# A change to a kernel

A Trainium2 kernel in raw Bass. Each change is traced through the code before it is run; then its result is given, and at the end why.

## The inputs

From the reference program:

~~~python
kernel_name = 'mk_gnn_preln_d4_gnn_r32_5a5eee'
~~~

The reference program's inputs, by name, type and shape:

~~~text
x: float32 [50000, 128]
src: int32 [50000]
dst: int32 [50000]
edge_weight: float32 [50000]
L0_gnn_W1: float32 [128, 128]
L0_gnn_b1: float32 [128]
L0_gnn_W2: float32 [128, 128]
L0_gnn_b2: float32 [128]
L1_gnn_W: float32 [128, 256]
L1_gnn_b: float32 [128]
L2_gnn_W_self1: float32 [128, 256]
L2_gnn_W_neigh1: float32 [128, 256]
L2_gnn_b1: float32 [256]
L2_gnn_W_self2: float32 [256, 128]
L2_gnn_W_neigh2: float32 [256, 128]
L2_gnn_b2: float32 [128]
L3_gnn_We1: float32 [257, 128]
L3_gnn_be1: float32 [128]
L3_gnn_We2: float32 [128, 128]
L3_gnn_be2: float32 [128]
L3_gnn_Wu1: float32 [256, 128]
L3_gnn_bu1: float32 [128]
L3_gnn_Wu2: float32 [128, 128]
L3_gnn_bu2: float32 [128]
L3_gnn_gamma: float32 [128]
L3_gnn_beta: float32 [128]
~~~

## The kernel

This version passes the check below. Parts that the changes do not touch are left out, as marked.

~~~python
from contextlib import ExitStack
import concourse.bass as bass
from concourse import mybir
F32 = mybir.dt.float32
F16 = mybir.dt.float16
I32 = mybir.dt.int32
ALU = mybir.AluOpType
ACT = mybir.ActivationFunctionType
ds = bass.ds
P = 128
NODES = 50000
EDGES = 50000
BLOCKS = 392
TILES = 392
NP = BLOCKS * P
PAD_NODE = NP - 1
STEPS = TILES + BLOCKS - 1
US = 27
SPINS = STEPS // US
SUMS = 9
LAPS = STEPS // SUMS
RING = 14
CH = 7
CHUNKS = TILES // CH
NLOADS = 23
TABW = [512, STEPS + 2 - 512, 512, STEPS + 2 - 512, TILES]
LEAD = 2
WS = STEPS + LEAD
Q4 = 4
BC = BLOCKS // Q4
GROUPS = BLOCKS // Q4
TURNS = GROUPS // 2
EPS = 1e-5
CREDIT = 9
assert SPINS * US == STEPS and NP >= NODES and CHUNKS % 2 == 0
class Chain:
    def __init__(self, eng, sem):
        self.eng, self.sem, self.done, self.i, self.k, self.per = eng, sem, 0, None, 0, 0
    def turn(self, i, per, first=0):
        self.i, self.k, self.per, self.first = i, 0, per, first
    def over(self, n):
        assert self.k == self.per, (self.k, self.per)
        self.done += (n - self.first) * self.per
        self.i = None
    def link(self, ins):
        ins.then_inc(self.sem, 1)
        if self.i is None:
            self.done += 1
            self.eng.wait_ge(self.sem, self.done)
        else:
            self.k += 1
            self.eng.wait_ge(self.sem, self.i * self.per + (self.done - self.first * self.per + self.k))
def staggered(eng, parts, chain=None, links=0):
    most = max(lag for lag, _ in parts)
    first = max(1, (most + 1) // 2)
    for n in range(2 * first):
        for lag, do in parts:
            if n >= lag:
                do(*divmod(n - lag, 2))
    with eng.Fori(first, TURNS) as i:
        if chain:
            chain.turn(i, 2 * links, first)
# ... lines 63 to 72 left out
def program(nc, a, out):
    with ExitStack() as ctx:
        def sb(name, shape, dt=F32):
            return ctx.enter_context(nc.sbuf_tensor(name, shape, dt))
        def sem(name):
            return ctx.enter_context(nc.semaphore(name))
        def pair(name):
            return [sem(f"{name}{k}") for k in range(2)]
        def dram(name, shape, dt=F32):
            return nc.dram_tensor(name, shape, dt).ap()
        edges = dram("edges_by_block", [NP, 4], I32)
        x_pad = dram("x_pad", [NP, P])
        agg = dram("agg", [BLOCKS + STEPS, P, P])
        tabs = [dram("table_a", [NP, P]), dram("table_b", [NP, P])]
        q_tab = dram("table_dst", [NP, P])
# ... lines 88 to 91 left out
        def rows(t, g):
            return t.rearrange("(g j p) d -> g p j d", j=Q4, p=P)[g]
        def sums(g):
            return agg.rearrange("b f n -> f b n")[:, ds(g * Q4, Q4), :]
        ident = sb("ident", [P, P]); ones = sb("ones", [P, P]); zero = sb("zero", [P, P])
        iota_i = sb("iota_i", [P, WS], I32); iota_f = sb("iota_f", [P, WS])
        iota_h = sb("iota_h", [P, BLOCKS], F16)
        upper = sb("upper", [P, P]); upper_h = sb("upper_h", [P, P], F16)
        lower_h = sb("lower_h", [P, P], F16); ones_h = sb("ones_h", [P, P], F16)
        zero_h = sb("zero_h", [P, P], F16)
        part_i = sb("part_i", [P, 1], I32); part_f = sb("part_f", [P, 1])
        src_o = sb("src_o", [P, TILES], I32); dst_o = sb("dst_o", [P, TILES], I32)
        ew_o = sb("ew_o", [P, TILES])
        cut_i = sb("cut_i", [P, TILES], I32)
        slo = sb("slo", [P, TILES]); shi = sb("shi", [P, TILES])
        dlo = sb("dlo", [P, TILES]); dhi = sb("dhi", [P, TILES + 1])
        oh_lo = sb("oh_lo", [P, 4, P], F16); oh_hi = sb("oh_hi", [P, 4, BLOCKS], F16)
        oh_bk = sb("oh_bk", [P, CH, BLOCKS], F16)
        junk = sb("junk", [P, 2, BLOCKS])
        deg = sb("deg", [P, BLOCKS]); nsrc = sb("nsrc", [P, BLOCKS])
        ndst = sb("ndst", [P, BLOCKS]); rdeg = sb("rdeg", [P, BLOCKS])
        cnt = sb("cnt", [BC, Q4]); cum = sb("cum", [BC, Q4]); before = sb("before", [BC, Q4])
        before_i = sb("before_i", [BC, Q4], I32); first = sb("first", [BC, Q4])
        start = sb("start", [BC, Q4]); diag = sb("diag", [BC, Q4, BC]); blk = sb("blk", [BC, Q4])
        ge = sb("ge", [BC, 512])
        b_row = sb("b_row", [P, WS]); keep = sb("keep", [P, WS]); t_row = sb("t_row", [1, WS])
        dest_f = sb("dest_f", [1, WS]); ls_row = sb("ls_row", [1, TILES])
        tab_t = sb("tab_t", [1, WS], I32); tab_dest = sb("tab_dest", [1, WS], I32)
        tab_last = sb("tab_last", [1, TILES], I32)
        posf = sb("posf", [P, 2 * CH])
        pos_i = [sb(f"pos_i{k}", [P, CH], I32) for k in range(2)]
        pack = [sb(f"pack{k}", [P, CH, 4], I32) for k in range(2)]
        e_in = sb("e_in", [BC, Q4, P * 4], I32); e_f = sb("e_f", [BC, P])
        srcT = sb("srcT", [P, TILES], I32); dstT = sb("dstT", [P, TILES], I32)
        dstF = sb("dstF", [P, TILES]); ewT = sb("ewT", [P, TILES])
        dstrel = sb("dstrel", [P, WS])
        six = [sb(f"six{k}", [P, CH], I32) for k in range(2)]
        dix = [sb(f"dix{k}", [P, CH], I32) for k in range(2)]
        M = sb("M", [P, RING, P]); GE = sb("GE", [P, RING, P])
        OH = sb("OH", [P, 3, P]); ACC = sb("ACC", [P, SUMS, P])
        w1 = sb("w1", [P, P]); w2 = sb("w2", [P, P])
        wl = sb("wl", [P, 2 * P]); wlT = sb("wlT", [P, 2, P])
        ws1 = sb("ws1", [P, 2 * P]); wn1 = sb("wn1", [P, 2 * P])
        w42 = sb("w42", [P, 2, 2, P])
        we1 = sb("we1", [P, 2, P]); we2 = sb("we2", [P, P])
        wu1 = sb("wu1", [P, 2, P]); wu2 = sb("wu2", [P, P])
        linb = sb("linb", [1, P])
        b1col = sb("b1col", [P, 2]); bu1col = sb("bu1col", [P, 1])
        b1bc = sb("b1bc", [P, P]); b2bc = sb("b2bc", [P, P]); we1c = sb("we1c", [P, P])
        gam = sb("gam", [P, P]); bet = sb("bet", [P, P])
        gam4 = sb("gam4", [P, 512]); bet4 = sb("bet4", [P, 512]); b2x4 = sb("b2x4", [P, 512])
        sb2x4 = sb("sb2x4", [P, 512]); be1x4 = sb("be1x4", [P, 512]); bu2x4 = sb("bu2x4", [P, 512])
        sb2bc = sb("sb2bc", [P, P]); be1bc = sb("be1bc", [P, P]); bu2bc = sb("bu2bc", [P, P])
        be2col = sb("be2col", [P, 1]); we2T = sb("we2T", [P, P]); wm = sb("wm", [P, P]); cm = sb("cm", [1, P])
        XS = sb("XS", [P, 2, 512])
        IN = sb("IN", [P, 2, 512]); XB = sb("XB", [P, 2, 512]); HB = sb("HB", [P, 2, 512])
        HT = sb("HT", [P, 2, 512]); Z = sb("Z", [P, 2, 512]); HO = sb("HO", [P, 2, 512])
        T1 = sb("T1", [P, 2, 512]); T2 = sb("T2", [P, 2, 512]); RB = sb("RB", [P, 2, 512])
        OB = sb("OB", [P, 2, 512]); AG = sb("AG", [P, 2, 512])
        MV = sb("MV", [P, 2, Q4, 2]); ST = sb("ST", [P, 2, Q4, 6])
        SC = sb("SC", [P, 2, Q4]); BI = sb("BI", [P, 2, Q4]); VE = sb("VE", [P, 2, Q4]); NM = sb("NM", [P, 2, Q4])
        mhalf = sb("mhalf", [P, BLOCKS])
        ps = [ctx.enter_context(nc.psum_tensor(f"ps{k}", [P, 512], F32)) for k in range(8)]
        def q(t):
            return t.rearrange("p (j d) -> p j d", j=Q4)
        s_const = sem("consts_made"); s_cv = sem("consts_cast"); s_load = sem("edges_loaded")
        s_pad = sem("padding_set"); s_w = sem("weights_loaded"); s_xp = sem("x_padded")
        s_w42 = sem("w_transposed"); s_split = sem("ids_split")
        s_oh = sem("hist_onehots"); s_hist = sem("hist_columns"); s_hz = sem("hist_cleared")
        s_deg = sem("degrees_read"); s_cnt = sem("block_counts"); s_cntc = sem("block_counts_read")
        s_cum = sem("before_counts"); s_deg1 = sem("degrees_clamped"); s_pow = sem("norms_made"); s_tabm = sem("table_products"); s_tabr = sem("table_reads")
        s_ge = sem("table_masks")
        s_diag = sem("diag_made"); s_base = sem("rank_bases"); s_rk = sem("rank_onehots")
        s_rank = sem("rank_products"); s_rr = sem("rank_reads"); s_pack = pair("rows_packed")
        s_scat = pair("rows_placed"); s_el = sem("sorted_loaded"); s_ec = sem("sorted_cast")
        s_et = sem("sorted_turned"); s_er = sem("sorted_read"); s_rel = sem("walk_ready")
        s_dt = sem("deg_turned"); s_dc = sem("deg_copied"); s_dr = sem("deg_rows_stored")
        s_wt = sem("lin_turned")
        pe_steps = sem("pe_steps"); acc_steps = sem("acc_steps"); oh_done = sem("onehots_done")
        tiles_ready = sem("tiles_ready"); idx_ready = sem("idx_ready")
        gathered = [sem(f"gathered{k}") for k in range(RING)]
        out_done = [sem(f"sum_written{k}") for k in range(SUMS)]
        slots_set = sem("slots_set"); gelu_own = sem("gelu_done")
        paced = sem("paced")
        link_v = sem("vector_link"); link_p = sem("pool_link")
        D = {w: pair(f"dense_{w}_") for w in "in stat coef out st mm z tr ht mean mma hid ev at mmb mmc gl nrm late".split()}
        IN_, STAT, COEF, OUT, ST_, MM, Z_, TR, HT_ = (D[w] for w in "in stat coef out st mm z tr ht".split())
        MEAN, MMA, HID, EV, AT, MMB, MMC, GL, NRM = (D[w] for w in "mean mma hid ev at mmb mmc gl nrm".split())
        ADDED, SUMMED, LATE, LSTORE = HID, AT, D["late"], MMC
        USES = {"in": [16, 16, 32, 32, 48, 32, 32], "late": [0, 0, 0, 0, 16, 0, 32], "mmc": [0, 0, 0, 0, 0, 32, 1],
                "st": [16, 16, 32, 32, 32, 32, 16], "hid": [0, 0, 1, 0, 1, 0, 1],
                "coef": [1, 0, 0, 0, 0, 0, 0], "stat": [1, 0, 1, 1, 0, 1, 1], "out": [1] * 7, "mm": [1, 1, 1, 0, 1, 1, 0],
                "z": [0, 1, 1, 1, 1, 1, 1], "tr": [1, 1, 1, 0, 1, 1, 1], "ht": [1, 1, 1, 0, 1, 1, 1],
                "ev": [0, 0, 1, 0, 0, 1, 0], "gl": [1, 1, 1, 0, 0, 1, 1], "mma": [0, 0, 0, 0, 1, 0, 0]}
        def at(d, w):
            return TURNS * sum(USES[w][:d]) if w in USES else 0
        block = ctx.enter_context(nc.Block())
        def from_table(eng, table, at_, n, most):
            return nc.values_load_multi_w_load_instructions(table[0:1, ds(at_, n)], engines=[eng.engine],
                                                            min_val=0, max_val=most)[1]
        def stand(eng):
            eng.sem_inc(paced, 1)
        def written(eng, ph):
            for k in range(SUMS):
                eng.wait_ge(out_done[k], 16 * LAPS * (ph + 1))
        def stored(eng, d):
            for k in range(2):
                eng.wait_ge(ST_[k], at(d + 1, "st"))
                if d == 5:
                    eng.wait_ge(LSTORE[k], at(6, "mmc"))
        @block.sync
        def _(sp):
# ... lines 204 to 238 left out
            sp.wait_ge(s_xp, 48)
            with sp.Fori(0, TURNS) as i:
                for b in range(2):
                    sp.wait_ge(OUT[b], i + at(0, "out"))
                    sp.dma_start(q(XB[:, b, :]), rows(x_pad, 2 * i + b)).then_inc(IN_[b], 16)
            for k in range(2):
                sp.wait_ge(s_scat[k], 16 * TILES // 2)
            for k in range(Q4):
                sp.dma_start(e_in[:, k, :], edges.rearrange("(k t p) f -> k t (p f)", k=Q4, p=P)[k]).then_inc(s_el, 16)
            sp.wait_ge(s_dc, 1)
            for k, t in enumerate((rdeg_row, deg_row)):
                sp.dma_start(t.rearrange("(k c) p -> c k p", k=Q4), q(OB[0:BC, k, :])).then_inc(s_dr, 16)
            sp.wait_ge(s_dr, 32)
            def walk(ph):
                sp.wait_ge(s_rel, 1)
                with sp.Fori(0, SPINS) as i:
                    places = from_table(sp, tab_dest, i * US, US, BLOCKS + STEPS - 1)
                    for j, to in enumerate(places):
                        s = i * US + j
                        sp.wait_ge(acc_steps, s + (CREDIT + STEPS * ph + 1))
                        sp.dma_start(agg.rearrange("b f n -> f b n")[:, ds(to, 1), :].rearrange("f o n -> f (o n)"), ACC[:, j % SUMS, :]).then_inc(out_done[j % SUMS], 16)
                written(sp, ph)
            walk(0)
# ... lines 262 to 273 left out
            def load4(i, b):
                g = 2 * i + b
                sp.wait_ge(TR[b], i + at(4, "tr"))
                sp.dma_start(q(IN[:, b, :]), sums(g)).then_inc(IN_[b], 16)
                sp.dma_start(q(HB[:, b, :]), rows(tabs[1], g)).then_inc(IN_[b], 16)
                sp.wait_ge(MMA[b], i + at(4, "mma"))
                sp.dma_start(RB[:, b, :], rdeg_row.rearrange("(g j) p -> g (j p)", j=Q4)[ds(g, 1), :].broadcast_to([P, 512])).then_inc(IN_[b], 16)
            def load4_state(i, b):
                sp.wait_ge(Z_[b], i + at(4, "z"))
                sp.dma_start(q(XB[:, b, :]), rows(state, 2 * i + b)).then_inc(LATE[b], 16)
# ... lines 284 to 293 left out
            def load6(i, b):
                g = 2 * i + b
                sp.wait_ge(TR[b], i + at(6, "tr"))
                sp.dma_start(q(IN[:, b, :]), sums(g)).then_inc(IN_[b], 16)
                sp.wait_ge(ADDED[b], i + at(6, "hid"))
                sp.dma_start(q(HB[:, b, :]), rows(h5_d, g)).then_inc(IN_[b], 16)
            def load6_late(i, b):
                g = 2 * i + b
                sp.wait_ge(MMB[b], i + at(6, "mmb"))
                sp.dma_start(RB[0:1, b, :], deg_row.rearrange("(g j) p -> g (j p)", j=Q4)[ds(g, 1), :]).then_inc(LATE[b], 16)
                sp.wait_ge(SUMMED[b], i + at(6, "at"))
                sp.dma_start(q(XB[:, b, :]), rows(state, g)).then_inc(LATE[b], 16)
            staggered(sp, [(0, load6), (1, load6_late)])
        @block.gpsimd
        def _(pool):
# ... lines 309 to 313 left out
            nc.gpsimd.memset(zero[:], 0.0).then_inc(s_const, 1)
            nc.gpsimd.iota(iota_i[:], [[1, WS]], base=0, channel_multiplier=0).then_inc(s_const, 1)
            nc.gpsimd.iota(part_i[:], [[1, 1]], base=0, channel_multiplier=1).then_inc(s_const, 1)
            pool.wait_ge(s_const, 4)
# ... lines 318 to 335 left out
                def coefs(i, b):
                    pool.wait_ge(STAT[b], i + (at(d, "stat") + 1))
                    stand(pool)
                    nc.gpsimd.tensor_scalar(NM[:, b, :], MV[:, b, :, 0], -1.0, None, ALU.mult)
                    link(nc.gpsimd.tensor_scalar(VE[:, b, :], MV[:, b, :, 1], EPS, None, ALU.add))
                    link(nc.gpsimd.tensor_tensor(SC[:, b, :], VE[:, b, :], mhalf[:, 0:Q4], ALU.pow))
                    if scaled:
                        link(nc.gpsimd.tensor_tensor(SC[:, b, :], SC[:, b, :], nsrc[:, ds(i * 2 * Q4 + b * Q4, Q4)], ALU.mult))
                    link(nc.gpsimd.tensor_tensor(BI[:, b, :], NM[:, b, :], SC[:, b, :], ALU.mult))
                    pool.sem_inc((COEF if d == 0 else Z_)[b], 1)
                def add_b2(i, b):
                    pool.wait_ge(IN_[b], i * 32 + (at(2, "in") + 32))
                    pool.wait_ge(STAT[b], i + at(2, "stat"))
                    stand(pool)
                    nc.gpsimd.tensor_tensor(XS[:, b, :], XB[:, b, :], b2x4[:, :], ALU.add).then_inc(ADDED[b], 1)
                def add_bu2(i, b):
                    pool.wait_ge(IN_[b], i * 32 + (at(6, "in") + 32))
                    pool.wait_ge(STAT[b], i + at(6, "stat"))
                    stand(pool)
                    nc.gpsimd.tensor_tensor(T1[:, b, :], HB[:, b, :], bu2x4[:, :], ALU.add).then_inc(ADDED[b], 1)
                def add_beta(i, b):
                    pool.wait_ge(LATE[b], i * 32 + (at(6, "late") + 32))
                    pool.wait_ge(OUT[b], i + at(6, "out"))
                    stand(pool)
                    nc.gpsimd.tensor_tensor(XS[:, b, :], XB[:, b, :], bet4[:, :], ALU.add).then_inc(SUMMED[b], 1)
# ... lines 361 to 364 left out
            def gather(table, idx, slot, done, add):
                nc.gpsimd.indirect_dma_start(
                    out=M[:, slot, :], out_offset=None, in_=table,
                    in_offset=bass.IndirectOffsetOnAxis(ap=idx, axis=0),
                    **({"compute_op": ALU.add} if add else {})).then_inc(done, 16)
            def walk(ph, table, d):
                stored(pool, d)
                def chunk(b, ready, last):
                    pool.wait_ge(idx_ready, ready)
                    if last is not None:
                        pool.wait_ge(pe_steps, last)
                    stand(pool)
                    for j in range(CH):
                        gather(table, six[b][:, j:j + 1], b * CH + j, gathered[b * CH + j], False)
                for b in range(2):
                    chunk(b, CHUNKS * ph + b + 1, None)
                with pool.Fori(1, CHUNKS // 2) as i:
                    for b in range(2):
                        last = pool.value_load(tab_last[0:1, ds(i * 2 * CH + ((b - 1) * CH - 1), 1)], min_val=0, max_val=STEPS - 1)
                        chunk(b, i * 2 + (CHUNKS * ph + b + 1), last + (CREDIT + STEPS * ph + 1))
# ... lines 385 to 405 left out
        def _(act):
            def relu(dst_, src_, scale, bias_=0.0, func=ACT.Relu):
                return nc.scalar.activation(dst_, src_, func, bias=bias_, scale=scale)
            def store(d, b, t, buf, g, done=ST_):
                act.dma_start(rows(t, g), q(buf[:, b, :])).then_inc(done[b], 16)
            def normed(d, src_, coef):
                def do(i, b):
                    act.wait_ge(D[coef][b], i + 1 + at(d, coef))
                    if d in (3, 5):
                        act.wait_ge(ST_[b], i * 32 + at(d, "st"))
                    if d != 3:
                        act.wait_ge(TR[b], i + at(d, "tr"))
                    stand(act)
                    for j in range(Q4):
                        last = relu(q(HO[:, b, :])[:, j, :], q(src_[:, b, :])[:, j, :], SC[:, b, j:j + 1], BI[:, b, j:j + 1])
                    last.then_inc(OUT[b], 1)
                return do
            def turned(d):
                def do(i, b):
                    act.wait_ge(TR[b], i + (at(d, "tr") + 1))
                    act.wait_ge(MM[b], i + at(d, "mm"))
                    stand(act)
                    nc.scalar.activation(HT[:, b, :], ps[b][:, :], ACT.Copy).then_inc(HT_[b], 1)
                return do
            def product(d):
                late = LSTORE if d == 5 else ST_
                def do(i, b):
                    act.wait_ge(MM[b], i + (at(d, "mm") + 1))
                    act.wait_ge(late[b], i * (32 if d == 5 else USES["st"][d]) + at(d, "mmc" if d == 5 else "st"))
                    stand(act)
                    nc.scalar.activation(T1[:, b, :], ps[2 + b][:, :], ACT.Copy).then_inc(GL[b], 1)
                    act.wait_ge(GL[b], i + (at(d, "gl") + 1))
                    store(d, b, tabs[d % 2], T1, i * 2 + b, late)
                    if d in (2, 5):
                        act.wait_ge(EV[b], i + (at(d, "ev") + 1))
                        store(d, b, state if d == 2 else q_tab, T2, i * 2 + b, late)
                return do
            staggered(act, [(0, normed(0, XB, "coef")), (1, product(0)), (0, turned(0))])
            def lists(h, b, ready):
                nc.scalar.activation(six[b][:, :], srcT[:, ds(h * CH, CH)], ACT.Copy).then_inc(ready, 1)
            def walk(ph):
                def forward(b, value):
                    for j in range(CH):
                        act.wait_ge(gathered[b * CH + j], value)
                        act.sem_inc(tiles_ready, 1)
                lists(0, 0, idx_ready)
                with act.Fori(0, CHUNKS // 2 - 1) as i:
                    for b in range(2):
                        lists(i * 2 + (b + 1), 1 - b, idx_ready)
                        forward(b, i * 16 + 16 * (CHUNKS // 2 * ph + 1))
                h = CHUNKS - 2
                lists(h + 1, 1, idx_ready)
                for b in range(2):
                    forward(b, 16 * CHUNKS // 2 * (ph + 1))
            act.wait_ge(s_rel, 1)
            act.wait_ge(s_pow, 2)
            walk(0)
            def hidden1(i, b):
                act.wait_ge(Z_[b], i + (at(1, "z") + 1))
                act.wait_ge(TR[b], i + at(1, "tr"))
                stand(act)
                for j in range(Q4):
                    last = relu(q(HO[:, b, :])[:, j, :], q(Z[:, b, :])[:, j, :], nsrc[:, ds(i * 2 * Q4 + (b * Q4 + j), 1)])
                last.then_inc(OUT[b], 1)
# ... lines 470 to 481 left out
            def turned4(i, b):
                act.wait_ge(TR[b], i + 1 + at(4, "tr"))
                act.wait_ge(MMA[b], i + at(4, "mma"))
                stand(act)
                nc.scalar.activation(HT[:, b, :], ps[0][:, :], ACT.Copy).then_inc(HT_[b], 1)
            def hidden4(i, b):
                act.wait_ge(MMA[b], i + 1 + at(4, "mma"))
                act.wait_ge(MM[b], i + at(4, "mm"))
                stand(act)
                nc.scalar.activation(T1[:, b, :], ps[2][:, :], ACT.Relu, bias=b1col[:, 0:1])
                nc.scalar.activation(T2[:, b, :], ps[3][:, :], ACT.Relu, bias=b1col[:, 1:2]).then_inc(HID[b], 1)
            def table4(i, b):
                act.wait_ge(MM[b], i + 1 + at(4, "mm"))
                act.wait_ge(ST_[b], i * 32 + at(4, "st"))
                stand(act)
                nc.scalar.activation(HO[:, b, :], ps[4 + b][:, :], ACT.Copy).then_inc(OUT[b], 1)
                act.wait_ge(OUT[b], i + 1 + at(4, "out"))
                store(4, b, tabs[0], HO, 2 * i + b)
                act.wait_ge(Z_[b], i + 1 + at(4, "z"))
                store(4, b, state, Z, 2 * i + b)
# ... lines 502 to 504 left out
            def normed5(i, b):
                norm5(i, b)
                act.wait_ge(OUT[b], i + 1 + at(5, "out"))
                store(5, b, h5_d, HO, 2 * i + b)
                store(5, b, state, Z, 2 * i + b)
# ... lines 510 to 512 left out
            def prepare(h, b):
                nc.scalar.activation(six[b][:, :], srcT[:, ds(h * CH, CH)], ACT.Copy)
                nc.scalar.activation(dix[b][:, :], dstT[:, ds(h * CH, CH)], ACT.Copy)
                for j in range(CH):
                    last = nc.scalar.activation(M[:, b * CH + j, :], we1c[:, :], ACT.Copy, scale=ewT[:, ds(h * CH + j, 1)])
                last.then_inc(slots_set, 1)
            def hidden(b, value, last):
                if last is not None:
                    act.wait_ge(pe_steps, last)
                for j in range(CH):
                    act.wait_ge(gathered[b * CH + j], value)
                    stand(act)
                    nc.scalar.activation(GE[:, b * CH + j, :], M[:, b * CH + j, :], ACT.Gelu).then_inc(tiles_ready, 1)
            prepare(0, 0)
            for b in range(2):
                act.wait_ge(tiles_ready, 5 * TILES + b * CH - CH) if b else None
                prepare(b + 1, 1 - b) if b == 0 else None
                hidden(b, 80 * half + 32, None)
            act.wait_ge(tiles_ready, 5 * TILES + 2 * CH)
            prepare(2, 0)
            with act.Fori(1, half - 1) as i:
                for b in range(2):
                    last = act.value_load(tab_last[0:1, ds(i * 2 * CH + ((b - 1) * CH - 1), 1)], min_val=0, max_val=STEPS - 1)
                    act.wait_ge(tiles_ready, i * 2 * CH + (5 * TILES + b * CH))
                    stand(act)
                    prepare(i * 2 + (b + 1), 1 - b)
                    hidden(b, i * 32 + (80 * half + 32), last + (CREDIT + STEPS * 5 + 1))
            for b in range(2):
                h = CHUNKS - 2 + b
                last = act.value_load(tab_last[0:1, CH * (h - 1) - 1:CH * (h - 1)], min_val=0, max_val=STEPS - 1)
                if b == 0:
                    act.wait_ge(tiles_ready, 6 * TILES - 2 * CH)
                    prepare(CHUNKS - 1, 1)
                hidden(b, 112 * half, last + (CREDIT + STEPS * 5 + 1))
            def turned6(i, b):
                act.wait_ge(TR[b], i + 1 + at(6, "tr"))
                act.wait_ge(MMB[b], i + at(6, "mmb"))
                stand(act)
                nc.scalar.activation(HT[:, b, :], ps[0][:, :], ACT.Copy)
                nc.scalar.activation(AG[:, b, :], ps[1][:, :], ACT.Copy).then_inc(HT_[b], 1)
            def hidden6(i, b):
                act.wait_ge(MMB[b], i + 1 + at(6, "mmb"))
                act.wait_ge(MMC[b], i + at(6, "mmc"))
                stand(act)
                nc.scalar.activation(T2[:, b, :], ps[4 + b][:, :], ACT.Gelu, bias=bu1col[:, 0:1]).then_inc(GL[b], 1)
            def normed6(i, b):
                act.wait_ge(Z_[b], i + 1 + at(6, "z"))
                act.wait_ge(OUT[b], i + at(6, "out"))
                stand(act)
                for j in range(Q4):
                    last = nc.scalar.activation(q(HO[:, b, :])[:, j, :], q(Z[:, b, :])[:, j, :], ACT.Identity,
                                                scale=SC[:, b, j:j + 1], bias=BI[:, b, j:j + 1])
                last.then_inc(NRM[b], 1)
            def store6(i, b):
                act.wait_ge(OUT[b], i + 1 + at(6, "out"))
                g = i * 2 + b
                if not isinstance(g, int) or g < GROUPS - 1:
                    rows_out = out[0:(GROUPS - 1) * 512].rearrange("(g j p) d -> g p j d", j=Q4, p=P)
                    act.dma_start(rows_out[g], q(OB[:, b, :])).then_inc(ST_[b], 16)
                    return
                r0 = (GROUPS - 1) * 512
                nb, rest = divmod(NODES - r0, P)
                act.dma_start(out[r0:r0 + nb * P].rearrange("(j p) d -> p j d", p=P),
                              q(OB[:, b, :])[:, 0:nb, :]).then_inc(ST_[b], 16)
                act.dma_start(out[r0 + nb * P:NODES], q(OB[:, b, :])[0:rest, nb, :]).then_inc(ST_[b], 16)
# ... lines 578 to 581 left out
        def _(pe):
# ... lines 583 to 592 left out
            for k in range(2):
                last = mm(ps[k][:, 0:BLOCKS], zero_h[:, :], oh_bk[:, 0, :], start=True, stop=False, skip_group_check=True)
            with pe.Fori(0, TILES // 2) as i:
                for c in range(2):
                    pe.wait_ge(s_oh, i * 2 + (c + 1))
# ... lines 598 to 602 left out
            for k in range(Q4):
                last = mm(ps[2][0:BC, k:k + 1], deg[:, k * BC:(k + 1) * BC], ones[:, 0:1], start=True, stop=True)
            last.then_inc(s_cnt, 1)
            pe.wait_ge(s_cntc, 1)
            mm(ps[3][0:BC, 0:Q4], upper[0:BC, 0:BC], cnt[:, :], start=True, stop=False)
            mm(ps[3][0:BC, 0:Q4], ones[0:BC, 0:BC], cum[:, :], start=False, stop=True).then_inc(s_cum, 1)
            pe.wait_ge(s_diag, 1)
            for k in range(2):
                for c in range(Q4):
                    last = mm(ps[4 + k][:, c * BC:(c + 1) * BC], ones[0:BC, :], diag[:, c, :],
                              start=(c == 0), stop=False, skip_group_check=True)
            last.then_inc(s_base, 1)
            with pe.Fori(0, TILES // (2 * CH)) as i:
                for c in range(2 * CH):
                    bank = ps[4 + c % 2][:, 0:BLOCKS]
# ... lines 618 to 623 left out
            for kind in range(5):
# ... lines 625 to 627 left out
                for c in range(Q4):
                    pe.wait_ge(s_ge, n + 1)
                    n += 1
                    last = mm(ps[2 + kind % 2][:, 0:w], ones[0:BC, :], ge[:, 0:w], start=(c == 0), stop=(c == Q4 - 1))
                    last.then_inc(s_tabm, 1)
            for k, t in enumerate((rdeg, deg)):
                for c in range(Q4):
                    last = nc.tensor.transpose(ps[k][0:BC, c * P:(c + 1) * P], t[:, c * BC:(c + 1) * BC], ident[:, :])
            last.then_inc(s_dt, 1)
            def block_products(bank, lhs, w):
                for j in range(Q4):
                    last = mm(q(bank[:, :])[:, j, :], lhs[:, j, :], w, start=True, stop=True)
                return last
            def turn_rows(bank, src_):
                for j in range(Q4):
                    last = nc.tensor.transpose(q(bank[:, :])[:, j, :], src_[:, j, :], ident[:, :])
                return last
            def dense_table(d, w):
                with pe.Fori(0, TURNS) as i:
                    for b in range(2):
                        pe.wait_ge(OUT[b], i + (at(d, "out") + 1))
                        pe.wait_ge(HT_[b], i + at(d, "ht"))
                        turn_rows(ps[b], q(HO[:, b, :])).then_inc(TR[b], 1)
                        pe.wait_ge(HT_[b], i + (at(d, "ht") + 1))
                        pe.wait_ge(GL[b], i + at(d, "gl"))
                        if d < 2:
                            block_products(ps[2 + b], q(HT[:, b, :]), w).then_inc(MM[b], 1)
                            continue
                        pe.wait_ge(EV[b], i + at(d, "ev"))
                        for j in range(Q4):
                            mm(q(ps[2 + b][:, :])[:, j, :], q(HT[:, b, :])[:, j, :], w[:, 0, :], start=True, stop=True)
                            o = q(ps[4 + b][:, :])[:, j, :]
                            last = mm(o, q(HT[:, b, :])[:, j, :], w[:, 1, :], start=True, stop=(d == 5))
                            if d == 2:
                                last = mm(o, ones[0:1, :], linb[:, :], start=False, stop=True)
                        last.then_inc(MM[b], 1)
            pe.wait_ge(s_dc, 1)
            dense_table(0, w1[:, :])
            for n in range(3 * Q4):
                pe.wait_ge(s_ec, n + 1)
                if n >= 2:
                    pe.wait_ge(s_er, n - 1)
                k, c = divmod(n, Q4)
                nc.tensor.transpose(ps[6 + n % 2][:, 0:BC], e_f[:, :], ident[0:BC, 0:BC]).then_inc(s_et, 1)
            def walk(ph):
                pe.wait_ge(s_rel, 1)
                with pe.Fori(0, SPINS) as i:
                    for j, t in enumerate(from_table(pe, tab_t, i * US, US, TILES - 1)):
                        s = i * US + j
                        slot = t % RING
                        ring = GE if ph == 5 else M
                        rows_ = ring[:, ds(slot, 1), :].rearrange("p o d -> p (o d)")
                        pe.wait_ge(tiles_ready, t + (TILES * ph + 1))
                        pe.wait_ge(oh_done, s + (WS * ph + 1))
                        pe.wait_ge(acc_steps, s + (CREDIT + STEPS * ph - 2))
                        mm(ps[j % 3][:, 0:P], OH[:, j % 3, :], rows_, start=True, stop=True).then_inc(pe_steps, 1)
            walk(0)
            dense_table(1, w2[:, :])
            walk(1)
            dense_table(2, wlT)
            walk(2)
            walk(3)
            def turn4(i, b):
                pe.wait_ge(IN_[b], i * 48 + (48 + at(4, "in")))
                pe.wait_ge(HT_[1 - b], i + b + at(4, "ht"))
                pe.wait_ge(MEAN[1 - b], i + b + at(4, "mean"))
                turn_rows(ps[0], q(HB[:, b, :]))
                turn_rows(ps[1], q(IN[:, b, :])).then_inc(TR[b], 1)
            def hidden4(i, b):
                pe.wait_ge(HT_[b], i + 1 + at(4, "ht"))
                pe.wait_ge(MEAN[b], i + 1 + at(4, "mean"))
                pe.wait_ge(HID[1 - b], i + b + at(4, "hid"))
                for h in range(2):
                    mm(ps[2 + h][:, :], ws1[:, h * P:(h + 1) * P], HT[:, b, :], start=True, stop=False)
                    last = mm(ps[2 + h][:, :], wn1[:, h * P:(h + 1) * P], RB[:, b, :], start=False, stop=True)
                last.then_inc(MMA[b], 1)
            def out4(i, b):
                pe.wait_ge(HID[b], i + 1 + at(4, "hid"))
                pe.wait_ge(OUT[b], i + at(4, "out"))
                pe.wait_ge(Z_[b], i + at(4, "z"))
                for j in range(Q4):
                    for k in range(2):
                        o = q(ps[4 + 2 * k + b][:, :])[:, j, :]
                        for h, t in enumerate((T1, T2)):
                            last = mm(o, q(t[:, b, :])[:, j, :], w42[:, h, k, :], start=(h == 0), stop=(h == 1))
                last.then_inc(MM[b], 1)
# ... lines 714 to 717 left out
            def turn6(i, b):
                pe.wait_ge(IN_[b], i * 32 + (32 + at(6, "in")))
                pe.wait_ge(HT_[1 - b], i + b + at(6, "ht"))
                turn_rows(ps[0], q(HB[:, b, :]))
                turn_rows(ps[1], q(IN[:, b, :])).then_inc(TR[b], 1)
            def hidden6(i, b):
                pe.wait_ge(HT_[b], i + 1 + at(6, "ht"))
                pe.wait_ge(LATE[b], i * 32 + (32 + at(6, "late")))
                pe.wait_ge(GL[b], i + at(6, "gl"))
                mm(ps[4 + b][:, :], wu1[:, 0, :], HT[:, b, :], start=True, stop=False)
                mm(ps[4 + b][:, :], wm[:, :], AG[:, b, :], start=False, stop=False)
                mm(ps[4 + b][:, :], cm[:, :], RB[0:1, b, :], start=False, stop=True).then_inc(MMB[b], 1)
            def out6(i, b):
                pe.wait_ge(GL[b], i + 1 + at(6, "gl"))
                pe.wait_ge(Z_[b], i + at(6, "z"))
                block_products(ps[6 + b], q(T2[:, b, :]), wu2[:, :]).then_inc(MMC[b], 1)
            staggered(pe, [(0, turn6), (1, hidden6), (2, out6)])
        @block.vector
        def _(dve):
# ... lines 737 to 739 left out
            v.memset(oh_bk[:], 0.0)
            v.memset(dhi[:, TILES:TILES + 1], 0.0)
            for k in range(2):
                v.memset(pack[k][:], 0)
            dve.sem_inc(acc_steps, CREDIT)
            dve.wait_ge(s_const, 6)
            v.tensor_copy(iota_f[:], iota_i[:]).then_inc(s_cv, 1)
            v.tensor_copy(iota_h[:], iota_i[:, 0:BLOCKS]).then_inc(s_cv, 1)
            v.tensor_copy(part_f[:], part_i[:])
            v.tensor_copy(upper_h[:], upper[:])
            v.tensor_copy(ones_h[:], ones[:])
            link(v.memset(zero_h[:], 0.0))
            v.tensor_tensor(lower_h[:], ones_h[:], upper_h[:], ALU.subtract).then_inc(s_cv, 1)
            dve.wait_ge(s_cv, 3)
            dve.wait_ge(s_load, 96)
            for t, lo, hi in ((src_o, slo, shi), (dst_o, dlo, dhi)):
                link(v.tensor_scalar(cut_i[:], t[:], P - 1, None, ALU.bitwise_and))
                link(v.tensor_copy(lo[:], cut_i[:]))
# ... lines 758 to 772 left out
            def hist_column(i, c, wait):
                if wait is not None:
                    dve.wait_ge(s_hist, wait)
                col = i * 2 + c
                for k, (lo, hi) in enumerate(((slo, shi), (dlo, dhi))):
                    v.tensor_scalar(oh_lo[:, 2 * c + k, :], iota_h[:, 0:P], lo[:, ds(col, 1)], None, ALU.is_equal)
                    last = v.tensor_scalar(oh_hi[:, 2 * c + k, :], iota_h[:, :], hi[:, ds(col, 1)], None, ALU.is_equal)
                last.then_inc(s_oh, 1)
            hist_column(0, 0, None)
            hist_column(0, 1, None)
            with dve.Fori(1, TILES // 2) as i:
                for c in range(2):
                    hist_column(i, c, i * 2 + (c - 1))
            dve.wait_ge(s_hist, TILES)
            v.tensor_copy(deg[:, :], ps[1][:, 0:BLOCKS]).then_inc(s_deg, 1)
            link(v.tensor_scalar(nsrc[:, :], ps[0][:, 0:BLOCKS], 1.0, None, ALU.max))
# ... lines 789 to 791 left out
            dve.wait_ge(s_cnt, 1)
            link(v.tensor_copy(cnt[:, :], ps[2][0:BC, 0:Q4]))
            link(v.memset(cum[:, 0:1], 0.0))
            for k in range(1, Q4):
                link(v.tensor_tensor(cum[:, k:k + 1], cum[:, k - 1:k], cnt[:, k - 1:k], ALU.add))
            dve.sem_inc(s_cntc, 1)
            dve.wait_ge(s_cum, 1)
            link(v.tensor_copy(before[:, :], ps[3][0:BC, 0:Q4]))
            for k in range(Q4):
                last = v.tensor_scalar(diag[:, k, :], ident[0:BC, 0:BC], before[:, k:k + 1], None, ALU.mult)
            last.then_inc(s_diag, 1)
            link(v.tensor_copy(before_i[:, :], before[:, :]))
            link(v.tensor_scalar(before_i[:, :], before_i[:, :], 7, None, ALU.logical_shift_right))
            link(v.tensor_copy(first[:, :], before_i[:, :]))
            for k in range(Q4):
                link(v.tensor_scalar(blk[:, k:k + 1], part_f[0:BC, :], float(k * BC), None, ALU.add))
            link(v.tensor_tensor(start[:, :], first[:, :], blk[:, :], ALU.add))
            def rank_onehot(col, c):
                v.tensor_scalar(oh_bk[:, c % CH, :], iota_h[:, :], dhi[:, ds(col, 1)], None, ALU.is_equal).then_inc(s_rk, 1)
            rank_onehot(0, 0)
            dve.sem_inc(s_rr, 2)
            with dve.Fori(0, TILES // (2 * CH)) as i:
                for c in range(2 * CH):
                    b = c // CH
# ... lines 816 to 819 left out
                    if c % CH == CH - 1:
                        dve.wait_ge(s_rr, i * 2 * CH + (c + 1 + 2))
                        dve.wait_ge(s_scat[b], i * (16 * CH))
                        stand(dve)
                        for f, t in enumerate((src_o[:, :], dst_o[:, :], ew_o[:, :].bitcast(I32))):
                            v.tensor_copy(pack[b][:, :, f], t[:, ds(i * 2 * CH + b * CH, CH)])
                        v.tensor_copy(pos_i[b][:, :], posf[:, b * CH:(b + 1) * CH]).then_inc(s_pack[b], 1)
            n = 0
            for kind in range(5):
                lo = 512 * (kind % 2) if kind < 4 else 0
                for c in range(Q4):
                    if n:
                        dve.wait_ge(s_tabm, n)
                    n += 1
                    col = (first if kind == 4 else start)[:, c:c + 1]
                    v.tensor_scalar(ge[:, 0:TABW[kind]], iota_f[0:BC, lo:lo + TABW[kind]], col, None,
                                    ALU.is_equal if kind in (2, 3) else ALU.is_ge).then_inc(s_ge, 1)
                dve.wait_ge(s_tabm, n)
                got = ps[2 + kind % 2]
                if kind < 2:
                    ins = v.tensor_scalar(b_row[:, lo:lo + TABW[kind]], got[:, 0:TABW[kind]], -1.0, None, ALU.add)
                elif kind < 4:
                    ins = v.tensor_scalar(keep[:, lo:lo + TABW[kind]], got[:, 0:TABW[kind]], -1.0, 1.0, ALU.mult, ALU.add)
                else:
                    ins = v.scalar_tensor_tensor(ls_row[:, :], got[0:1, 0:TILES], -1.0, iota_f[0:1, 0:TILES], ALU.add, ALU.add)
                chain.link(ins)
                dve.sem_inc(s_tabr, 1)
            link(v.memset(keep[:, STEPS:STEPS + 1], 0.0))
            link(v.tensor_tensor(t_row[:, :], iota_f[0:1, :], b_row[0:1, :], ALU.subtract))
            link(v.scalar_tensor_tensor(dest_f[:, 0:STEPS], t_row[:, 0:STEPS], float(BLOCKS), keep[0:1, 1:STEPS + 1], ALU.add, ALU.mult))
            link(v.tensor_tensor(dest_f[:, 0:STEPS], dest_f[:, 0:STEPS], b_row[0:1, 0:STEPS], ALU.add))
            v.tensor_copy(tab_t[:, 0:STEPS], t_row[:, 0:STEPS])
            v.tensor_copy(tab_dest[:, 0:STEPS], dest_f[:, 0:STEPS])
            link(v.tensor_copy(tab_last[:, :], ls_row[:, :]))
            link(v.tensor_scalar(b_row[:, :], b_row[:, :], float(P), None, ALU.mult))
            dve.wait_ge(s_dt, 1)
            for k in range(2):
                last = v.tensor_copy(OB[0:BC, k, :], ps[k][0:BC, :])
            last.then_inc(s_dc, 1)
            def norm(b, src_):
                for j in range(Q4):
                    last = v.bn_stats(ST[:, b, j, :], src_[:, j, :])
                link(last)
                stand(dve)
                for j in range(Q4):
                    last = v.bn_aggr(MV[:, b, j, :], ST[:, b, j, :])
                return last
            with dve.Fori(0, TURNS) as i:
                chain.turn(i, 2 * 1)
                for b in range(2):
                    dve.wait_ge(IN_[b], i * 16 + 16 + at(0, "in"))
                    dve.wait_ge(OUT[b], i + at(0, "out"))
                    norm(b, q(XB[:, b, :])).then_inc(STAT[b], 1)
                chain.over(TURNS)
            dve.wait_ge(s_el, 64)
            for n in range(3 * Q4):
                k, c = divmod(n, Q4)
                part = slice(c * BC, (c + 1) * BC)
                if n:
                    dve.wait_ge(s_et, n)
                field = e_in[:, c, :].rearrange("t (p f) -> t p f", f=4)[:, :, k]
                v.tensor_copy(e_f[:, :], field.bitcast(F32) if k == 2 else field).then_inc(s_ec, 1)
                dve.wait_ge(s_et, n + 1)
                got = ps[6 + n % 2][:, 0:BC]
                if k == 0:
                    v.tensor_copy(srcT[:, part], got).then_inc(s_er, 1)
                elif k == 1:
                    v.tensor_copy(dstT[:, part], got)
                    v.tensor_copy(dstF[:, part], got).then_inc(s_er, 1)
                else:
                    v.tensor_copy(ewT[:, part], got).then_inc(s_er, 1)
            dve.wait_ge(s_er, 3 * Q4)
            link(v.memset(dstrel[:, STEPS:WS], -1.0))
            with dve.Fori(0, SPINS) as i:
                for j, t in enumerate(from_table(dve, tab_t, i * US, US, TILES - 1)):
                    v.tensor_tensor(dstrel[:, ds(i * US + j, 1)], dstF[:, ds(t, 1)], b_row[:, ds(i * US + j, 1)], ALU.subtract)
            link(v.memset(ACC[:, :, :], 0.0))
            dve.sem_inc(s_rel, 1)
            def walk(ph):
                def onehot(s, k):
                    dve.wait_ge(pe_steps, s + (CREDIT + STEPS * ph - 2))
                    v.tensor_scalar(OH[:, k % 3, :], iota_f[:, 0:P], dstrel[:, ds(s, 1)], None, ALU.is_equal).then_inc(oh_done, 1)
                for k in range(LEAD):
                    onehot(k, k)
                with dve.Fori(0, SPINS) as i:
                    for j in range(US):
                        s = i * US + j
                        onehot(i * US + (j + LEAD), j + LEAD)
                        dve.wait_ge(pe_steps, s + (CREDIT + STEPS * ph + 1))
                        dve.wait_ge(acc_steps, s + (CREDIT + STEPS * ph))
                        dve.wait_ge(out_done[j % SUMS], i * (16 * US // SUMS) + (16 * LAPS * ph + 16 * (j // SUMS)))
                        v.scalar_tensor_tensor(ACC[:, j % SUMS, :], ACC[:, (j - 1) % SUMS, :], keep[:, ds(s, 1)], ps[j % 3][:, 0:P],
                                               ALU.mult, ALU.add).then_inc(acc_steps, 1)
            def per_block(b, bank, scale, other, i):
                for j in range(Q4):
                    last = v.scalar_tensor_tensor(q(Z[:, b, :])[:, j, :], q(bank)[:, j, :],
                                                  scale[:, ds((i * 2 + b) * Q4 + j, 1)], other(j), ALU.mult, ALU.add)
                return last
            dve.wait_ge(s_pow, 2)
            walk(0)
            with dve.Fori(0, TURNS) as i:
                for b in range(2):
                    dve.wait_ge(IN_[b], i * 16 + (at(1, "in") + 16))
# ... lines 923 to 925 left out
            def state2(i, b):
                dve.wait_ge(IN_[b], i * 32 + (at(2, "in") + 32))
                dve.wait_ge(ADDED[b], i + (at(2, "hid") + 1))
                dve.wait_ge(OUT[b], i + at(2, "out"))
                link(per_block(b, IN[:, b, :], ndst, lambda j: q(XS[:, b, :])[:, j, :], i))
                norm(b, q(Z[:, b, :])).then_inc(STAT[b], 1)
            def self2(i, b):
                dve.wait_ge(MM[b], i + (at(2, "mm") + 1))
                dve.wait_ge(ST_[b], i * 32 + at(2, "st"))
                stand(dve)
                link(v.tensor_tensor(T2[:, b, :], ps[4 + b][:, :], Z[:, b, :], ALU.add))
                dve.sem_inc(EV[b], 1)
            staggered(dve, [(2, self2), (0, state2)], chain, 3)
            walk(2)
            with dve.Fori(0, TURNS) as i:
                chain.turn(i, 2 * 2)
                for b in range(2):
# ... lines 943 to 949 left out
            def mean4(i, b):
                dve.wait_ge(TR[b], i + (at(4, "tr") + 1))
                dve.wait_ge(IN_[b], i * 48 + (at(4, "in") + 48))
                v.tensor_tensor(RB[:, b, :], ps[1][:, :], RB[:, b, :], ALU.mult).then_inc(MEAN[b], 1)
            def state4(i, b):
                dve.wait_ge(LATE[b], i * 16 + (16 + at(4, "late")))
                dve.wait_ge(MM[b], i + (1 + at(4, "mm")))
                dve.wait_ge(ST_[b], i * 32 + at(4, "st"))
                link(v.tensor_tensor(Z[:, b, :], ps[6 + b][:, :], XB[:, b, :], ALU.add))
                v.tensor_tensor(Z[:, b, :], Z[:, b, :], sb2x4[:, :], ALU.add).then_inc(Z_[b], 1)
            staggered(dve, [(0, mean4), (3, state4)], chain, 1)
            walk(4)
            def state5(i, b):
                dve.wait_ge(IN_[b], i * 32 + (32 + at(5, "in")))
                dve.wait_ge(OUT[b], i + at(5, "out"))
                dve.wait_ge(ST_[b], i * 32 + at(5, "st"))
                link(per_block(b, IN[:, b, :], rdeg, lambda j: q(XB[:, b, :])[:, j, :], i))
                norm(b, q(Z[:, b, :])).then_inc(STAT[b], 1)
            def dst_half(i, b):
                dve.wait_ge(MM[b], i + (1 + at(5, "mm")))
                dve.wait_ge(LSTORE[b], i * 32 + at(5, "mmc"))
                v.tensor_tensor(T2[:, b, :], ps[4 + b][:, :], be1x4[:, :], ALU.add).then_inc(EV[b], 1)
            staggered(dve, [(2, dst_half), (0, state5)], chain, 2)
            walk(5)
            def updated6(i, b):
                dve.wait_ge(ADDED[b], i + (1 + at(6, "hid")))
                dve.wait_ge(MMC[b], i + (1 + at(6, "mmc")))
                dve.wait_ge(NRM[b], i + at(6, "nrm"))
                link(v.tensor_tensor(Z[:, b, :], T1[:, b, :], ps[6 + b][:, :], ALU.add))
                norm(b, q(Z[:, b, :])).then_inc(STAT[b], 1)
            def out6(i, b):
                dve.wait_ge(NRM[b], i + (1 + at(6, "nrm")))
                dve.wait_ge(SUMMED[b], i + (1 + at(6, "at")))
                dve.wait_ge(ST_[b], i * 16 + at(6, "st"))
                link(v.tensor_tensor(OB[:, b, :], HO[:, b, :], gam4[:, :], ALU.mult))
                link(v.tensor_tensor(OB[:, b, :], OB[:, b, :], XS[:, b, :], ALU.add))
                dve.sem_inc(OUT[b], 1)
            staggered(dve, [(2, updated6), (3, out6)], chain, 4)
_INS = ["x", "src", "dst", "edge_weight", "L0_gnn_W1", "L0_gnn_b1", "L0_gnn_W2", "L0_gnn_b2", "L1_gnn_W",
# ... lines 989 to 991 left out
def kernel(**inputs):
# ... lines 993 to 997 left out
    for name in _INS:
        arr = _np.ascontiguousarray(inputs[name])
        arrays[f"in_{name}"] = arr
        args[name] = nc.dram_tensor(f"in_{name}", arr.shape, mybir.dt.from_np(arr.dtype), kind="ExternalInput").ap()
    out = nc.dram_tensor("out_0", (NODES, P), F32, kind="ExternalOutput").ap()
# ... lines 1003 to 1006 left out
~~~

## The check

Each version is built for the chip and then run in the instruction-level simulator with its race detector on. The run must end, and the outputs must be finite and agree with the reference within bounds. A version can fail by a data race, a semaphore race, a deadlock, NaN or inf, wrong values, a read of memory that it has not written, or a refusal by the build. The simulator fills memory that was never written with NaN and refuses most reads of bytes that still belong to an earlier tile.

## Change 1, to the kernel above

~~~diff
--- before.py
+++ after.py
@@ -125,6 +125,7 @@
         srcT = sb("srcT", [P, TILES], I32); dstT = sb("dstT", [P, TILES], I32)
         dstF = sb("dstF", [P, TILES]); ewT = sb("ewT", [P, TILES])
         dstrel = sb("dstrel", [P, WS])
+        t_bc = sb("t_bc", [BC, WS]); sel = sb("sel", [BC, 2, STEPS]); e_dst = sb("e_dst", [BC, Q4, P])
         six = [sb(f"six{k}", [P, CH], I32) for k in range(2)]
         dix = [sb(f"dix{k}", [P, CH], I32) for k in range(2)]
         M = sb("M", [P, RING, P]); GE = sb("GE", [P, RING, P])
@@ -164,7 +165,7 @@
         s_diag = sem("diag_made"); s_base = sem("rank_bases"); s_rk = sem("rank_onehots")
         s_rank = sem("rank_products"); s_rr = sem("rank_reads"); s_pack = pair("rows_packed")
         s_scat = pair("rows_placed"); s_el = sem("sorted_loaded"); s_ec = sem("sorted_cast")
-        s_et = sem("sorted_turned"); s_er = sem("sorted_read"); s_rel = sem("walk_ready")
+        s_et = sem("sorted_turned"); s_er = sem("sorted_read"); s_rel = sem("walk_ready"); s_sel = sem("tile_masks"); s_selm = sem("tile_products")
         s_dt = sem("deg_turned"); s_dc = sem("deg_copied"); s_dr = sem("deg_rows_stored")
         s_wt = sem("lin_turned")
         pe_steps = sem("pe_steps"); acc_steps = sem("acc_steps"); oh_done = sem("onehots_done")
@@ -669,6 +670,11 @@
                     pe.wait_ge(s_er, n - 1)
                 k, c = divmod(n, Q4)
                 nc.tensor.transpose(ps[6 + n % 2][:, 0:BC], e_f[:, :], ident[0:BC, 0:BC]).then_inc(s_et, 1)
+            for c in range(Q4):
+                pe.wait_ge(s_sel, c + 1)
+                for h, (lo, hi) in enumerate(((0, 512), (512, STEPS))):
+                    last = mm(ps[4 + h][:, 0:hi - lo], e_dst[:, c, :], sel[:, c % 2, lo:hi], start=(c == 0), stop=(c == Q4 - 1))
+                last.then_inc(s_selm, 1)
             def walk(ph):
                 pe.wait_ge(s_rel, 1)
                 with pe.Fori(0, SPINS) as i:
@@ -846,6 +852,7 @@
                 dve.sem_inc(s_tabr, 1)
             link(v.memset(keep[:, STEPS:STEPS + 1], 0.0))
             link(v.tensor_tensor(t_row[:, :], iota_f[0:1, :], b_row[0:1, :], ALU.subtract))
+            link(v.tensor_tensor(t_bc[:, :], iota_f[0:BC, :], b_row[0:BC, :], ALU.subtract))
             link(v.scalar_tensor_tensor(dest_f[:, 0:STEPS], t_row[:, 0:STEPS], float(BLOCKS), keep[0:1, 1:STEPS + 1], ALU.add, ALU.mult))
             link(v.tensor_tensor(dest_f[:, 0:STEPS], dest_f[:, 0:STEPS], b_row[0:1, 0:STEPS], ALU.add))
             v.tensor_copy(tab_t[:, 0:STEPS], t_row[:, 0:STEPS])
@@ -884,15 +891,20 @@
                 if k == 0:
                     v.tensor_copy(srcT[:, part], got).then_inc(s_er, 1)
                 elif k == 1:
+                    v.tensor_copy(e_dst[:, c, :], e_f[:, :])
                     v.tensor_copy(dstT[:, part], got)
                     v.tensor_copy(dstF[:, part], got).then_inc(s_er, 1)
                 else:
                     v.tensor_copy(ewT[:, part], got).then_inc(s_er, 1)
             dve.wait_ge(s_er, 3 * Q4)
             link(v.memset(dstrel[:, STEPS:WS], -1.0))
-            with dve.Fori(0, SPINS) as i:
-                for j, t in enumerate(from_table(dve, tab_t, i * US, US, TILES - 1)):
-                    v.tensor_tensor(dstrel[:, ds(i * US + j, 1)], dstF[:, ds(t, 1)], b_row[:, ds(i * US + j, 1)], ALU.subtract)
+            for c in range(Q4):
+                if c >= 2:
+                    dve.wait_ge(s_selm, c - 1)
+                v.tensor_scalar(sel[:, c % 2, :], t_bc[:, 0:STEPS], blk[:, c:c + 1], None, ALU.is_equal).then_inc(s_sel, 1)
+            dve.wait_ge(s_selm, Q4)
+            for h, (lo, hi) in enumerate(((0, 512), (512, STEPS))):
+                link(v.tensor_tensor(dstrel[:, lo:hi], ps[4 + h][:, 0:hi - lo], b_row[:, lo:hi], ALU.subtract))
             link(v.memset(ACC[:, :, :], 0.0))
             dve.sem_inc(s_rel, 1)
             def walk(ph):
~~~

### Trace

1. The diff in order:
 - New SBUF: `t_bc` [98, 785], `sel` [98, 2, 783], `e_dst` [98, 4, 128], all fp32.
 - New semaphores: `s_sel`, `s_selm`.
 - PE: after the 12 sorted transposes, four rounds of two matmuls into `ps[4]` columns 0:512 and `ps[5]` columns 0:271.
 - DVE: `t_bc = iota_f - b_row`, linked, beside `t_row`.
 - DVE: for k == 1, `e_dst[:, c, :]` is copied from `e_f`.
 - DVE: the register-indexed loop filling `dstrel` is removed. In its place come four masks into `sel` and two subtractions from PSUM.

2. Space. The growth per partition is 3140 + 6264 + 2048 = 11452 bytes. The old tensors add up as follows:
 - constants through `dhi`: 22692
 - through `ge`: 45476
 - through `tab_last`: 67452
 - through `dstrel`: 85904
 - through `ACC`: 106496
 - weights and biases: 135184
 - twelve 4096-byte dense buffers: 184336
 - small ones and `mhalf`: 186288

 The new total is 197740. The Trainium skill's SBUF page gives about 208 KiB usable, 212992 bytes, so some 15 KB remain. Semaphores go from about 109 to 111, under the 256 on the core, of which some are reserved.

3. `t_bc`. Is `b_row` still the block number when it is read? The order is `t_row` (linked), `t_bc` (linked), then later `link(v.tensor_scalar(b_row[:, :], b_row[:, :], float(P), ...))`. `t_bc` therefore reads it before scaling. `b_row` has 785 columns written by kinds 0 and 1 (512 + 273) on all 128 partitions, and both inputs start at partition 0. Thus `t_bc[r, s] = s - b(s)`, the tile of step s, the same on each of 98 rows.

4. Values of the product. `blk[t, c] = t + 98c`, and `sel[t, s]` is 1 where the step's tile equals that. `e_f` at n = 4 + c holds dst with tile row t on partitions and edge p in columns. A matmul computes lhsT.T @ rhs, so the sum over c gives `out[p, s] = dst[p, tile(s)]`, which is what `dstF[:, t]` held.
 - s = 0: tile 0, row 0 of c = 0.
 - A step on tile 200: c = 2, row 4.
 - s = 782: tile 391, c = 3, row 97.

 Each column has one nonzero term, at most 50175 times 1.0, with finite zeros elsewhere. The operands are fp32. The body of `mm` is left out, but `cum` and `cnt` use it on fp32 counts of comparable size. Subtracting `b_row` times 128 matches the old formula exactly.

5. The e_dst copy against the transposes. At n = 4, DVE writes `e_f` with `then_inc(s_ec, 1)`. PE transposes after `s_ec` 5 and increments `s_et` to 5. DVE waits for `s_et` 5 and then copies `e_f` to `e_dst`. The read-after-write is closed through PE, because the transpose could not run before the write completed. PE and DVE both only read `e_f` there.

6. Is the next write of `e_f` ordered after that read? At n = 5, DVE waits for `s_et` 5, already met, and overwrites `e_f`. Between the read and the write stand two DVE copies, into `dstT` and `dstF`, and no semaphore covers the read. The same happens at n = 6, 7 and 8. This is a write after a read on one engine. The skill's PSUM page calls VectorE's queue strict FIFO, and its VectorE page says a held-back next operation does not start before the pipe has emptied. Its warning concerns a read after a write, where the writer's tail is late. Here the earlier instruction has consumed its inputs before a later one three places behind produces output. The data is safe; only a detector stricter than the engine about this pattern could object.

7. `e_dst` towards PE. The copies carry no increment, but the `dstF` copy behind each one carries `s_er`. DVE waits for `s_er` 12 before any mask, and each mask increments `s_sel`. PE reads `e_dst` after `s_sel`, so slots 0 to 3, written at n = 4 to 7, are complete. VectorE's FIFO gives the order between each copy and the `dstF` copy behind it.

8. Slots of `sel`.
 - c = 0 writes slot 0 and c = 1 writes slot 1.
 - c = 2 waits for `s_selm` 1, the h = 1 matmul of c = 0. Matmuls complete in program order, so h = 0 is done too.
 - c = 3 waits for 2.
 - PE round c waits for c + 1.

 After the masks, DVE waits for 4. The increments are single-producer and monotone, with no cycle: PE reaches the rounds after its twelfth transpose, which DVE has already fed.

9. Banks 4 and 5. They last held rank bases and rank products, which DVE read out before its last `s_rr` wait of the rank loop. `dense_table(0)` takes the d < 2 branch, banks 0 to 3, and the sorted transposes use 6 and 7. The first matmul in each bank has `start=True`, clearing that bank's bits; h = 0 and h = 1 are in different banks, so the interleaved groups do not disturb one another. The widths 512 and 271 fit a bank. Earlier rank rounds may leave an accumulation open, as their flags are partly left out. DVE reads only after `s_selm` 4, so no bank is shared in time.

10. The final subtractions. `ps[4]` 0:512 fills `dstrel` 0:512 and `ps[5]` 0:271 fills 512:783; `memset` covers 783:785. Each has one PSUM input, which VectorE may read. Both are linked before `sem_inc(s_rel, 1)`, so `onehot` sees complete columns. The chain is outside a turn, since `chain.over(TURNS)` reset `i`, so its absolute count remains right.

11. The removed loop. It took away a DVE register load of `tab_t`, with no semaphore that others await. PE still reads `tab_t` after `s_rel`, and the linked `tab_last` copy follows the write of `tab_t`. No other printed line reads `dstF`.

12. Weighing. No deadlock, wrong index, uninitialised byte or space refusal appears. The riskiest new access is the `e_dst` copy reading `e_f` before DVE's own next overwrite, closed by VectorE's in-order queue behind `dve.wait_ge(s_et, n + 1)`. The forecast is a pass, with a small remaining chance of a reported race there.

Verdict before the run: it passes the check (chance of passing: 84 in 100).

### Result

The version failed with a data race.

~~~text
RaceCondition: Single-core race (core 0)
WRITE(e_f) without proper synchronization with prior op READ(e_f) which is DVE instruction #3869, but this WRITE is only synchronized with DVE instructions through #3868.
Prior Instruction I-11710 : DVE TensorCopy wait:S[sorted_turned]>=5 out=[dt.float32@e_dst_set:[[512, 98], [1, 128]]] in=[dt.float32@e_f_set:[[128, 98], [1, 128]]] 
Current Instruction I-11714 : DVE TensorCopy wait:S[sorted_turned]>=5 out=[dt.float32@e_f_set:[[128, 98], [1, 128]]] in=[dt.int32@e_in_set+513:[[2048, 98], [4, 128]]]  update:S[sorted_cast]++1
~~~

## Why change 1 failed

Another version passed the same check. Against the failing version:

~~~diff
--- before.py
+++ after.py
@@ -891,7 +891,7 @@
                 if k == 0:
                     v.tensor_copy(srcT[:, part], got).then_inc(s_er, 1)
                 elif k == 1:
-                    v.tensor_copy(e_dst[:, c, :], e_f[:, :])
+                    v.tensor_copy(e_dst[:, c, :], field)
                     v.tensor_copy(dstT[:, part], got)
                     v.tensor_copy(dstF[:, part], got).then_inc(s_er, 1)
                 else:
~~~

At n = 4, DVE runs `v.tensor_copy(e_dst[:, c, :], e_f[:, :])`. At n = 5 it runs `v.tensor_copy(e_f[:, :], ...)` after `dve.wait_ge(s_et, n)`, a wait for 5. The message shows exactly this pair: `e_in_set+513` is 512 + 1, so c = 1, k = 1, and both instructions wait for `sorted_turned` 5. PE raises that count once its transpose follows the n = 4 cast, so it proves only DVE work up to that cast. The `e_dst` copy is issued after the wait, carries no increment and is in no wait before the overwrite. Hence "only synchronized with DVE instructions through #3868".

The repair reads `field` instead, a view of `e_in`. For k = 1 that is the same int32 column the cast turned into `e_f`, and nothing printed rewrites `e_in` afterwards. It removes the second reader of `e_f`, so it is a cure.

The deciding rule, as the message shows it: on the Vector engine a read and a later write of the same buffer need a wait or an explicit drain between them. On a chip the data is likely safe (not run). The Trainium skill (VectorE page) measures stale data for read-after-write and says one intervening op removes it; here two DVE copies stand between read and write. It gives no rule for write-after-read.

The trace in hindsight. Step 6 found the exact pair and the missing cover: "no semaphore covers the read". It then closed it with queue order, and step 12 called it "closed by VectorE's in-order queue behind `dve.wait_ge(s_et, n + 1)`". That wait comes before the read, so it cannot cover it. The assumption was that the race detector accepts FIFO order for write-after-read. The code spoke against that: `Chain.link` puts a semaphore wait after dependent DVE instructions, and before the change only PE read `e_f`, with `s_et` returned before each overwrite. The `s_er` path does not help either: before the transpose that raises `s_et` to 5, PE's `pe.wait_ge(s_er, n - 1)` at n = 4 asks only for 3, while the `dstF` copy behind the `e_dst` copy raises `s_er` to 5.

Step 6 cited the skill's rule for a held op but did not show that the overwrite is held: the DRAIN section adds that an op which is not held starts earlier. Step 5 stands as far as the read-after-write goes. The counts in steps 3, 4 and 8 recount correctly.

To carry over. When a change adds a second reader to a reused buffer, check that the semaphore guarding the next overwrite is raised after that reader, even when reader and writer share the Vector engine. A wait met before the read does not cover that read.
